# A change to a kernel

A Trainium2 kernel in Tile. Each change is traced through the code before it is run; then its result is given, and at the end why.

## The inputs

The reference program's inputs, by name, type and shape:

~~~text
x: float32 [6250, 256]
src: int32 [100000]
dst: int32 [100000]
edge_weight: float32 [100000]
L0_gnn_W0: float32 [256, 256]
L0_gnn_b0: float32 [256]
L0_gnn_g0: float32 [256]
L0_gnn_beta0: float32 [256]
L0_gnn_W1: float32 [256, 256]
L0_gnn_b1: float32 [256]
L0_gnn_g1: float32 [256]
L0_gnn_beta1: float32 [256]
L0_ffn_Wr: float32 [256, 8]
L0_ffn_br: float32 [8]
L0_ffn_ln_g: float32 [8, 256]
L0_ffn_ln_b: float32 [8, 256]
L0_ffn_W1: float32 [8, 256, 1024]
L0_ffn_b1: float32 [8, 1024]
L0_ffn_W2: float32 [8, 1024, 256]
L0_ffn_b2: float32 [8, 256]
L1_gnn_W_self: float32 [256, 256]
L1_gnn_b_self: float32 [256]
L1_gnn_W_msg: float32 [256, 256]
L1_gnn_b_msg: float32 [256]
L1_gnn_ln_gamma: float32 [256]
L1_gnn_ln_beta: float32 [256]
L1_ffn_attention_mask: float32 [8, 1, 1, 512]
L1_ffn_wr: float32 [256, 1]
L1_ffn_br: float32 [1]
L1_ffn_w1: float32 [256, 1024]
L1_ffn_b1: float32 [1024]
L1_ffn_w2: float32 [1024, 256]
L1_ffn_b2: float32 [256]
~~~

## The kernel

This version passes the check below. Parts that the changes do not touch are left out, as marked.

~~~python
from contextlib import ExitStack
import concourse.bass as bass
import concourse.tile as tile
from concourse import mybir
F32 = mybir.dt.float32
F16 = mybir.dt.float16
I32 = mybir.dt.int32
AF = mybir.ActivationFunctionType
OP = mybir.AluOpType
AX = mybir.AxisListType
PSUM = bass.MemoryType.PSUM
SYNC = mybir.DependencyInfo(mybir.DependencyClass.Sync, mybir.DependencyReason.DATA)
N = 6250
D = 256
E = 100000
P = 128
NB = 49
NPAD = NB * P
SB = 256
NI = 25
R = 18
NR = (E + R - 1) // R
JG = 7
NJG = NB // JG
IC = NI * R
SX = 16.0
SW = 64.0
EPS = 1e-5
FAR = 16384
NE = 8
HID = 1024
TB = 256
REG = NPAD + TB
NBLK = 56
ROW = 2 * D + 8
NPERM = NE * REG + TB
WC1 = 2 * 2 * HID + 24
WCOL = WC1 + 8 * 2 * D + D
C2 = (E + P - 1) // P
KK = N // 2 - 1
LEAD = 7
HOTJ = 5
REST = 42
ATB = 5
PARTS = [0], [1, 2], [3, 4, 5, 6]
PRE = -60
OT = 8
# ... lines 48 to 53 stand in the diff
def bc(ap, shape):
    return ap.to_broadcast(shape)
def bc_rows(ap, n):
    return bass.AP(tensor=ap.tensor, offset=ap.offset, ap=[[0, n], [1, ap.shape[1]]])
class K:
    def __init__(self, ctx, tc, A):
        self.ctx, self.tc, self.nc, self.A = ctx, tc, tc.nc, A
        self.ed, self.lin, self.rows = {}, {}, {}
    def pool(self, name, bufs=1, psum=False):
        if psum:
            return self.tc.tile_pool(name=name, bufs=bufs, space=PSUM)
        return self.tc.tile_pool(name=name, bufs=bufs)
    def consts(self):
        nc = self.nc
        cp = self.cp
        def iota(name, shape, pattern, base, cm, dt):
            f = cp.tile(shape, F32, name=name + "f")
            nc.gpsimd.iota(f, pattern=pattern, base=base, channel_multiplier=cm,
                           allow_small_or_imprecise_dtypes=True)
            if dt == F32:
                return f
            h = cp.tile(shape, F16, name=name)
            nc.vector.tensor_copy(h, f)
            return h
        self.pidx = iota("pidx", [P, 1], [[0, 1]], 0, 1, F32)
        jp = iota("jp", [P, P], [[1, P]], 0, -1, F32)
        self.jblk = iota("jblk", [P, NB], [[1, NB]], 0, 0, F32)
        self.iotaB = iota("iotaB", [P, NBLK], [[1, NBLK]], 0, 0, F32)
        self.identf = cp.tile([P, P], F32, name="identf")
        nc.vector.tensor_scalar(self.identf, jp, 0.0, None, op0=OP.is_equal)
        self.ident = cp.tile([P, P], F16, name="ident")
# ... lines 85 to 95 left out
    def rsqrt(self, out, var, n, eps, scale=1.0):
        nc = self.nc
        t = self.wk.tile([P, n], F32, name=f"rs{n}")
        s2 = 1.0 / (scale * scale)
        nc.vector.tensor_scalar(t, var, s2, eps * s2, op0=OP.mult, op1=OP.add)
        nc.gpsimd.tensor_tensor(out, t, self.mhalf[:, :n], op=OP.pow)
    def norm0(self, g, pool, low):
# ... lines 103 to 107 left out
        st = pool.tile([P, JG, 6], F32, name="st0")
        mv = pool.tile([P, JG, 2], F32, name="mv0")
        for c in range(JG):
            nc.vector.bn_stats(st[:, c, :], xb[:, c, :])
            yield 3
        for c in range(JG):
            nc.vector.bn_aggr(mv[:, c, :], st[:, c, :])
        yield 2
        t = pool.tile([P, JG], F32, name="t0")
        s2 = 1.0 / (SX * SX)
        nc.vector.tensor_scalar(t, mv[:, :, 1], s2, EPS * s2, op0=OP.mult, op1=OP.add)
        rs = pool.tile([P, JG], F32, name="rs0")
        yield 2
        nc.gpsimd.tensor_tensor(rs, t, self.mhalf[:, :JG], op=OP.pow)
        yield 6
        nm = pool.tile([P, JG], F32, name="nm0")
        nc.vector.scalar_tensor_tensor(nm, mv[:, :, 0], -1.0, rs, op0=OP.mult, op1=OP.mult)
        yield 2
        xf = pool.tile([P, JG, D], F32, name="xf", bufs=1)
        for c in range(JG):
            j = g * JG + c
            ap = dict(bias=nm[:, c:c + 1], scale=rs[:, c:c + 1])
            nc.scalar.activation(xf[:, c, :], xb[:, c, :], AF.Identity, **ap)
            nc.scalar.activation(self.x0hl[:, j, 0:D], xb[:, c, :], AF.Identity, **ap)
# ... lines 132 to 134 left out
    def windows(self, pool):
        nc, A = self.nc, self.A
        NH = A["heads"].shape[1]
        hi = pool.tile([P, NH], I32, name="hi")
        nc.sync.dma_start(hi, A["heads"])
        yield
        hb = pool.tile([P, NH], I32, name="hb")
        nc.vector.tensor_scalar(hb, hi, 7, None, op0=OP.arith_shift_right)
        for gs in PARTS:
# ... lines 144 to 155 left out
            idx = pool.tile([P, n], I32, name=f"idx{n}")
# ... lines 157 to 179 left out
    def edges(self, g, pool, late):
# ... lines 181 to 183 left out
        ti = pool.tile([P, JG, R], I32, name="ti")
        tj = pool.tile([P, JG, R], I32, name="tj")
# ... lines 186 to 260 left out
    def split(self, out_hi, out_lo, src, scale, tmp):
        nc = self.nc
        nc.vector.tensor_scalar(out_hi, src, scale, None, op0=OP.mult)
        nc.vector.scalar_tensor_tensor(out_lo, src, scale, out_hi, op0=OP.mult, op1=OP.subtract)
    def lin_weights(self, pool, tmp, name, scale):
# ... lines 266 to 272 left out
        self.split(h[:, :, 0, :], h[:, :, 1, :], f, scale, tmp)
    def row2(self, pool, tmp, names, scale):
# ... lines 275 to 286 left out
        self.split(hi, lo, f, scale, tmp)
# ... lines 288 to 298 left out
    def setup(self, big, tw):
# ... lines 300 to 314 left out
        for n in ("w0t", "w1t"):
            yield from self.lin_weights(big, tw, n, SW)
            yield 6
        for n, s in (("b0", SX * SW), ("b1", SX * SW), ("eb2", SW)):
            yield from self.row2(big if n != "eb2" else tw, tw, [n], s)
# ... lines 320 to 324 left out
        nc.vector.tensor_scalar(t[:, :, 10:12], t[:, :, 10:12], SX, None, op0=OP.mult)
# ... lines 326 to 348 left out
    def p4_pools(self, ctx):
        self.pa = ctx.enter_context(self.pool("pa", 2, True))
        self.p4 = ctx.enter_context(self.pool("p4", 1, True))
        self.px = ctx.enter_context(self.pool("px4", 1, True))
        self.pf = ctx.enter_context(self.pool("pf", 2, True))
        self.py = ctx.enter_context(self.pool("py", 1, True))
        self.w4 = ctx.enter_context(self.pool("w4", 1))
# ... lines 356 to 364 left out
    def build(self, i, g, d, s):
# ... lines 366 to 368 left out
        at = self.wa.tile([P, JG, SB], F16, name="at", bufs=ATB)
        for t in range(JG):
# ... lines 371 to 373 left out
            if t % 2 or t == JG - 1:
                nc.scalar.copy(at[:, t - t % 2:t + 1, 0:w], p[:, 0:t % 2 + 1, 0:w])
            if t == JG - 1:
                nc.sync.dma_start(self.AT[i, :, js, 0:w], at[:, :, 0:w])
            yield at
    def apply(self, i, j, first, last, at, xhl, extra, acc):
        nc = self.nc
        for h in range(min(2, NB - 2 * i)):
            w = at[:, j % JG, h * P:(h + 1) * P]
# ... lines 383 to 403 left out
    def linear(self, uT, W, brow):
        nc = self.nc
        ph = self.bank(1, (D,))
        nc.tensor.matmul(ph, self.ones, brow, start=True, stop=False)
        for k in range(2):
            for a, b in ((0, 0), (0, 1), (1, 0)):
                nc.tensor.matmul(ph, uT[:, a, k, :], W[:, k, b, :], start=False, stop=(k == 1 and a == 1))
        return ph
    def stats(self, ph, eps, s=""):
        nc, wp = self.nc, self.wp
        st = wp.tile([P, 6], F32, name="st" + s)
        mv = wp.tile([P, 2], F32, name="mv" + s)
        nc.vector.bn_stats(st, ph)
        nc.vector.bn_aggr(mv, st)
        t = wp.tile([P, 1], F32, name="ve" + s)
        nc.vector.tensor_scalar(t, mv[:, 1:2], eps, None, op0=OP.add)
        return t, mv
    def spread(self, todo, n, gen, slots):
        for k in slots:
            todo.setdefault(n + k, []).append(gen)
    def run_todo(self, todo, n=None):
        for m in (sorted(todo) if n is None else [n]):
            for f in todo.pop(m, []):
# ... lines 427 to 429 left out
    def graph(self, big, ewx):
        nc = self.nc
        todo = {}
# ... lines 433 to 435 left out
        self.Ew = ew.tile([P, NB, 2 * R], I32, name="Ew")
# ... lines 437 to 442 left out
        tiles = [(p, i, j) for p in range(last + 1) for i in range(NI) for j in parts[p]]
# ... lines 444 to 447 left out
        def steps(gen, k=999):
            for _ in range(k):
# ... lines 450 to 459 left out
        for _ in range(10):
# ... lines 461 to 463 left out
        for _ in self.edges(0, pool, False):
            pass
        self.at(todo, PRE + 4, win)
        self.at(todo, PRE + 5, norm)
        for t in range(JG):
            self.at(todo, PRE + 5 * t, self.bucket(0, t, pool, po, pr0, False))
        for p in range(last):
            k, m = len(PARTS[p + 1]), begin[p + 1] - begin[p]
            for q, g in enumerate(PARTS[p + 1]):
                for t in range(JG):
                    n = begin[p] + (m - REST) * (q * JG + t) // (k * JG)
                    if t == 0:
                        self.at(todo, max(n - 20, -20), self.edges(g, pool, True))
                    self.at(todo, n, self.bucket(g, t, pool, po, pr, True))
                self.at(todo, begin[p] + q * (m - 120) // k, self.norm0(g, n0, nc.gpsimd))
        for n in range(PRE, 0):
            self.tick(todo, n)
        pre.close()
        self.at(todo, 5, self.setup(big, bk.enter_context(self.pool("tw"))))
        ats = {}
        def builds():
            todo = [(i, j // JG) for p, i, j in tiles if j % JG == 0]
            hot = [self.hots(*todo.pop(0))]
            for p, i, j in tiles:
                if j % JG == 0:
                    b = self.build(i, j // JG, *hot.pop())
                if j % JG == HOTJ and todo:
                    hot.append(self.hots(*todo.pop(0)))
# ... lines 492 to 494 left out
        for _ in range(LEAD):
            next(b, None)
        for n, (p, i, j) in enumerate(tiles):
# ... lines 498 to 501 left out
            if j == parts[p][0]:
                acc = [self.pu.tile([P, D + 2], F32, name=f"acc{h}") for h in range(2)]
                for h in range(nt(i)):
                    if p < last:
                        self.at(todo, n + len(parts[p]) + 1 + 3 * h, self.partial(2 * i + h, acc[h], p))
                    else:
                        self.spread(todo, n + len(parts[p]) + 14 * h, self.post_a(2 * i + h, acc[h], True), self.SLOTS_A)
            next(b, None)
            self.apply(i, j, j == parts[p][0], j == parts[p][-1], ats[i, j // JG], self.x0hl, 1, acc)
            self.tick(todo, n)
# ... lines 512 to 514 left out
        def load(k):
            if k < NI * NJG:
                i, g = divmod(k, NJG)
                w = min(SB, NPAD - i * SB)
                at = self.wa.tile([P, JG, SB], F16, name="at", bufs=ATB)
                nc.sync.dma_start(at[:, :, 0:w], self.AT[i, :, g * JG:(g + 1) * JG, 0:w])
                ats[i, g] = at
        for k in range(ATB - 1):
            load(k)
        prep = self.prep_experts()
        for k in range(NI * NB):
            n = n0 + k
            i, j = divmod(k, NB)
            if j == 0:
                acc = [self.pu.tile([P, D + 2], F32, name=f"acc{h}") for h in range(2)]
                for h in range(nt(i)):
                    self.spread(todo, n + NB + 24 * h, self.post_b(2 * i + h, acc[h]), self.SLOTS_B)
            if j % JG == 0:
                load(k // JG + ATB - 1)
            self.apply(i, j, j == 0, j == NB - 1, ats[i, j // JG], self.x1hl, 0, acc)
            self.tick(todo, n)
            if k % 14 == 0:
                next(prep, None)
        while todo:
            n += 1
            self.tick(todo, n)
        for _ in prep:
# ... lines 542 to 547 left out
    def post_a(self, blk, acc, part=False):
# ... lines 549 to 551 left out
        if part:
            pa = [wp.tile([P, D + 1], F32, name="xr", bufs=2 * len(PARTS) - 2) for _ in PARTS[1:]]
# ... lines 554 to 573 left out
        ph = self.linear(uT, self.lin["w0t"], self.rows["b0"])
        yield
        t, mv = self.stats(ph, EPS * (SX * SW) ** 2)
        yield
        rs = wp.tile([P, 1], F32, name="rs")
        nc.gpsimd.tensor_tensor(rs, t, self.mhalf[:, :1], op=OP.pow)
        yield
        hn = wp.tile([P, D], F32, name="hn")
        nc.vector.tensor_scalar(hn, ph, mv[:, 0:1], rs, op0=OP.subtract, op1=OP.mult)
        yield
        nc.gpsimd.tensor_mul(hn, hn, self.g0)
        nc.gpsimd.tensor_add(hn, hn, self.be0)
        yield
        hh = wp.tile([P, D], F32, name="h")
        nc.scalar.activation(hh, hn, AF.Silu)
        nc.scalar.activation(self.x1hl[:, blk, 0:D], hh, AF.Copy, scale=SX)
        hs = wp.tile([P, D], F32, name="hs")
        nc.scalar.activation(hs, hh, AF.Copy, scale=SX)
        nc.gpsimd.tensor_sub(self.x1hl[:, blk, D:2 * D], hs, self.x1hl[:, blk, 0:D])
        nc.sync.dma_start(self.H1F[blk * P:(blk + 1) * P, :], hs)
    def post_b(self, blk, acc):
# ... lines 595 to 610 left out
        ph = self.linear(uT, self.lin["w1t"], self.rows["b1"])
        yield
        t, mv = self.stats(ph, EPS * (SX * SW) ** 2)
        yield
        rs = wp.tile([P, 1], F32, name="rs")
        nc.gpsimd.tensor_tensor(rs, t, self.mhalf[:, :1], op=OP.pow)
        yield
        hn = wp.tile([P, D], F32, name="hn")
        nc.vector.tensor_scalar(hn, ph, mv[:, 0:1], rs, op0=OP.subtract, op1=OP.mult)
        yield
        nc.gpsimd.tensor_mul(hn, hn, self.g1)
        nc.gpsimd.tensor_add(hn, hn, self.be1)
        yield
        hh = wp.tile([P, D], F32, name="h")
        nc.scalar.activation(hh, hn, AF.Silu)
# ... lines 626 to 630 left out
        t, mv = self.stats(x1, EPS, "b")
        yield
        rs = wp.tile([P, 1], F32, name="rsb")
        nc.gpsimd.tensor_tensor(rs, t, self.mhalf[:, :1], op=OP.pow)
        yield
        nm = wp.tile([P, 1], F32, name="nm")
        nc.vector.scalar_tensor_tensor(nm, mv[:, 0:1], -1.0, rs, op0=OP.mult, op1=OP.mult)
        xt = wp.tile([P, D], F32, name="xt")
        nc.scalar.activation(xt, x1, AF.Identity, bias=nm, scale=rs)
        yield
        t, mv = self.stats(xt, EPS, "c")
        rs = wp.tile([P, 1], F32, name="rsc")
        nc.gpsimd.tensor_tensor(rs, t, self.mhalf[:, :1], op=OP.pow)
# ... lines 644 to 648 left out
        xT = wp.tile([P, 2, P], F32, name="xT")
        nc.scalar.copy(xT, pX)
        rs2 = wp.tile([P, 1], F32, name="rs2")
        nc.vector.tensor_scalar(rs2, rs, SX, None, op0=OP.mult)
        nm = wp.tile([P, 1], F32, name="nmc")
        nc.vector.scalar_tensor_tensor(nm, mv[:, 0:1], -1.0, rs2, op0=OP.mult, op1=OP.mult)
        xn = wp.tile([P, D], F32, name="xn")
        nc.scalar.activation(xn, xt, AF.Identity, bias=nm, scale=rs2)
        yield
        pr = self.bank(2, (24,))
        for k in range(2):
            nc.tensor.matmul(pr[:, 0:8], xT[:, k, :], self.Wr[:, k, :], start=(k == 0), stop=(k == 1))
# ... lines 661 to 683 left out
        nc.scalar.activation(th, dl, AF.Tanh, scale=0.5)
# ... lines 685 to 691 left out
        pi = wp.tile([P, 2], I32, name="pi", bufs=3)
# ... lines 693 to 698 left out
        for k in range(2):
            nc.gpsimd.memset(self.spacer, 0.0)
            st = nc.gpsimd.indirect_dma_start(
                out=self.PERM, out_offset=bass.IndirectOffsetOnAxis(ap=pi[:, k:k + 1], axis=0),
                in_=rf, in_offset=None)
            if self.scat and k:
                self.tc.declare_no_dep(st.ins, self.scat[-1].ins, reason="rows of another expert")
            if len(self.scat) > 1:
                self.tc.add_manual_dep(st.ins, self.scat[-2].ins.name, SYNC, reason="one scatter at a time may be open")
            self.scat.append(st)
# ... lines 709 to 729 left out
    def block_map(self, pool, ps):
# ... lines 731 to 733 left out
        ri = pool.tile([P, 8], I32, name="rbi")
# ... lines 735 to 740 left out
        ci = pool.tile([P, 8], I32, name="ci")
# ... lines 742 to 769 left out
        self.ebi = self.cp.tile([P, NBLK], I32, name="ebi")
        nc.vector.tensor_copy(self.ebi, self.ebf)
        self.roi = self.cp.tile([P, NBLK], I32, name="roi")
        nc.vector.tensor_copy(self.roi, ro)
    def experts(self):
        nc, tc = self.nc, self.tc
        W, XR, XT, HH, IDX, WT = {}, {}, {}, {}, {}, {}
        def load(b):
            if b >= NBLK:
                return
            e = nc.sync.value_load(self.ebi[0:1, b:b + 1], min_val=0, max_val=NE - 1)
            r = nc.sync.value_load(self.roi[0:1, b:b + 1], min_val=0, max_val=NE * REG)
            XR[b] = self.wx.tile([P, 2, ROW // 2], F32, name="xrw", bufs=4)
            nc.sync.dma_start(XR[b], self.PERM[bass.ds(r, TB), :].rearrange("(m p) c -> p m c", p=P))
            for n, (o, m) in enumerate(((0, WC1), (WC1, WCOL))):
                w = self.wx.tile([P, (m - o) // 2], F32, name=f"wt{n}", bufs=3)
                W[b, n] = w.bitcast(F16)
                nc.sync.dma_start(w, self.WPK[bass.ds(e, 1), :, o // 2:m // 2].rearrange("e p c -> p (e c)"))
        def turn(b):
# ... lines 789 to 798 left out
            XT[b] = self.wx.tile([P, 2, 2, TB], F16, name="xT", bufs=2)
            gb = W[b, 0][:, 4 * HID + 16:WC1].bitcast(F32)
            xe = self.wx.tile([P, 2, TB], F32, name="xe")
            for k in range(2):
                nc.scalar.activation(xe[:, k, :], pT[:, 0, k, :], AF.Identity, bias=gb[:, 2 + k:3 + k],
                                     scale=gb[:, k:k + 1])
# ... lines 805 to 820 left out
            IDX[b] = self.wx.tile([P, 2], I32, name="ti", bufs=3)
            nc.vector.tensor_scalar(IDX[b], z, -1.0, None, op0=OP.add)
        def hidden(b):
            w = W[b, 0]
            bias = w[:, 4 * HID:WC1].bitcast(F32)
            HH[b] = self.wx.tile([P, 2, 8, TB], F16, name="hh", bufs=2)
            for c in range(0, 8, 2):
                ph = self.ph.tile([P, 2, TB], F32, name="ph")
                hf = self.wx.tile([P, 2, TB], F32, name="hf", bufs=3)
                for d in range(2):
                    n = 0
                    for k in range(2):
                        for a, q in ((0, 0), (0, 1), (1, 0)):
                            o = (k * 2 + q) * HID + (c + d) * P
                            nc.tensor.matmul(ph[:, d, :], w[:, o:o + P], XT[b][:, a, k, :], start=(n == 0), stop=(n == 5))
                            n += 1
                for d in range(2):
                    nc.scalar.activation(hf[:, d, :], ph[:, d, :], AF.Gelu, bias=bias[:, c + d:c + d + 1],
                                         scale=1.0 / (SX * SW))
# ... lines 840 to 844 left out
                py = self.py.tile([P, D], F32, name="py")
# ... lines 846 to 856 left out
        load(0)
        load(1)
        turn(0)
        prep = self.prep4()
        for b in range(NBLK + 1):
            if b < NBLK:
                load(b + 2)
# ... lines 864 to 868 left out
        for _ in prep:
            pass
    def prep4(self):
        nc, A, b4, tw = self.nc, self.A, self.b4, self.tw4
        self.srci = b4.tile([P, C2], I32, name="srci")
        nc.sync.dma_start(self.srci, A["src2"])
        yield
        di = tw.tile([P, C2], I32, name="di")
# ... lines 877 to 886 left out
        self.wrv, self.brv = self.vec(b4, "wrv"), self.vec(b4, "brv")
# ... lines 888 to 890 left out
        yield from self.row2(b4, tw, ["bself", "bmsg"], SX * SW)
        yield
        yield from self.row2(b4, tw, ["fb2"], SW)
# ... lines 894 to 915 left out
        yield from self.flag2(tw)
        self.ws = b4.tile([P, NB], F32, name="ws")
        self.mask = b4.tile([P, NB], F32, name="mask")
    def norm2(self):
        nc = self.nc
        self.wk = self.w2
        for g in range(NB // JG):
# ... lines 923 to 925 left out
            st = self.w2.tile([P, JG, 6], F32, name="st2")
            mv = self.w2.tile([P, JG, 2], F32, name="mv2")
            for c in range(JG):
                nc.vector.bn_stats(st[:, c, :], xb[:, c, :])
                nc.vector.bn_aggr(mv[:, c, :], st[:, c, :])
            rs = self.w2.tile([P, JG], F32, name="rs2")
            self.rsqrt(rs, mv[:, :, 1], JG, EPS, SX)
            nm = self.w2.tile([P, JG], F32, name="nm2")
            nc.vector.scalar_tensor_tensor(nm, mv[:, :, 0], -1.0, rs, op0=OP.mult, op1=OP.mult)
            xf = self.w2.tile([P, JG, D], F32, name="xf2", bufs=2)
            for c in range(JG):
                nc.scalar.activation(xf[:, c, :], xb[:, c, :], AF.Identity, bias=nm[:, c:c + 1], scale=rs[:, c:c + 1])
# ... lines 938 to 948 left out
    def flag2(self, pool):
# ... lines 950 to 954 left out
        for c in range(C2):
# ... lines 956 to 960 left out
            else:
                runs.append([c, c + 1, v])
        for n, (a, b, v) in enumerate(runs):
            nc.gpsimd.memset(lo[:, a:b], float(v[0]))
            nc.gpsimd.memset(hi[:, a:b], float(v[1]))
            if n % 8 == 7:
                yield
        yield
        nc.vector.tensor_tensor(lo, self.dstf, lo, op=OP.is_ge)
        yield
        nc.vector.tensor_tensor(hi, self.dstf, hi, op=OP.is_lt)
        yield
        nc.vector.tensor_mul(lo, lo, hi)
        yield
        nc.vector.tensor_scalar(hi, self.dstf, float(FAR), None, op0=OP.is_equal)
        yield
        nc.vector.tensor_add(lo, lo, hi)
        yield
        nc.vector.tensor_mul(hi, self.w8, self.w8)
        yield
        nc.vector.tensor_scalar(hi, hi, (SU * WMAX) ** 2, None, op0=OP.is_lt)
        yield
        nc.vector.tensor_mul(lo, lo, hi)
        yield
        c = pool.tile([P, 1], F32, name="fc2")
        nc.vector.tensor_reduce(c, lo, op=OP.add, axis=AX.X)
        ch = pool.tile([P, 1], F16, name="fh2")
        nc.vector.tensor_copy(ch, c)
        yield
        pf = self.pk.tile([P, 1], F32, name="pc")
        nc.tensor.matmul(pf, self.ones, ch, start=True, stop=True)
        yield
        self.fl2 = self.cp.tile([P, 1], I32, name="fl2")
# ... lines 994 to 1007 stand in the diff
            nc.vector.tensor_mul(s, s, v)
            yield 1
            nc.vector.scalar_tensor_tensor(out, s, 1.5, y, op0=OP.add, op1=OP.mult)
            yield 1
# ... lines 1012 to 1021 stand in the diff
        assert not todo or min(todo) >= n
        for gen in todo.pop(n, []):
# ... lines 1024 to 1033 stand in the diff
            G = {"g": g, "n": n, "done": 0, "b0": sum(self.GS[:g])}
            blocks += [(G, q) for q in range(n)]
        if agg is not None:
            for j, (G, q) in enumerate(blocks):
                if q == 0:
                    gen = self.group(G)
                    next(gen)
                u = self.w4.tile([P, D], F32, name="u4", bufs=2)
                nc.sync.dma_start(u, agg[j * P:(j + 1) * P, 0:D])
                nc.vector.tensor_scalar(u, u, SU, None, op0=OP.mult)
                for _ in self.post2(G, q, u):
                    pass
                if q == G["n"] - 1:
                    for _ in gen:
                        pass
# ... lines 1049 to 1055 stand in the diff
        wr = wctx.enter_context(self.pool("wr"))
        rng = [self.chunk_range(j) for j in range(NB)]
        raw, ring, todo = {}, {}, {}
        nxt = [0, 0]
        def gathers(upto):
            while nxt[0] < min(upto, C2):
                c = nxt[0]
                raw[c] = wr.tile([P, D], F32, name="raw", bufs=RAW)
                nc.gpsimd.indirect_dma_start(out=raw[c], out_offset=None, in_=self.XN2,
                                             in_offset=bass.IndirectOffsetOnAxis(ap=self.srci[:, c:c + 1], axis=0))
                nxt[0] += 1
        def weighted(upto):
            while nxt[1] < min(upto, C2):
                c = nxt[1]
                gathers(c + RAW)
                t, w, f = wr.tile([P, 2, D], F16, name="rows", bufs=RING), self.w8[:, c:c + 1], raw.pop(c)
                nc.scalar.activation(t[:, 0, :], f, AF.Copy, scale=w)
                nc.vector.scalar_tensor_tensor(t[:, 1, :], f, w, t[:, 0, :], op0=OP.mult, op1=OP.subtract)
                ring[c] = t
                nxt[1] += 1
        hot = {}
        def onehots():
            for j in range(NB):
                lo, hi = rng[j]
                dr = self.w4.tile([P, 32], F16, name="dr", bufs=3)
                nc.vector.tensor_scalar(dr[:, 0:hi - lo], self.dstf[:, lo:hi], float(-P * j), None, op0=OP.add)
                for c0 in range(lo, hi, OT):
                    T = min(OT, hi - c0)
                    d = self.w4.tile([P, P, OT], F16, name="d4", bufs=HOTS + 2)
                    nc.vector.tensor_tensor(d[:, :, 0:T], bc(dr[:, None, c0 - lo:c0 - lo + T], [P, P, T]),
                                            self.iotaO[:, :, 0:T], op=OP.is_equal)
                    hot[j, c0] = d
                    yield
        hots = onehots()
        for _ in range(HOTS):
            next(hots)
        n = 0
        weighted(rng[0][1])
        for j, (G, q) in enumerate(blocks):
            if q == 0:
                gen = self.group(G)
                next(gen)
            lo, hi = rng[j]
# ... lines 1099 to 1104 stand in the diff
            for c in range(lo, hi):
                if (c - lo) % OT == 0:
                    next(hots, None)
                    d = hot.pop((j, c))
                weighted(hi + -(-(nhi - hi) * (c - lo + 1) // (hi - lo)))
                for a in range(2):
                    nc.tensor.matmul(pa, d[:, :, (c - lo) % OT], ring[c][:, a, :], start=(c == lo and a == 0),
                                     stop=(c == hi - 1 and a == 1))
# ... lines 1113 to 1122 stand in the diff
    def post2(self, G, q, agg, wait=1):
        nc, w4 = self.nc, self.w4
        j = G["b0"] + q
        xu = w4.tile([P, 2, D], F32, name="xu4", bufs=2)
        nc.sync.dma_start(xu[:, 0, :], self.XN2[j * P:(j + 1) * P, :])
        yield wait
        nc.scalar.copy(xu[:, 1, :], agg)
        yield 3
        yield from self.acquire("px")
        pT = self.px.tile([P, 4, P], F32, name="pT")
# ... lines 1133 to 1149 stand in the diff
        nc.vector.bn_aggr(G["mv"][:, q, :], G["st"][:, q, :])
        G["done"] += 1
# ... lines 1152 to 1181 stand in the diff
                nc.vector.tensor_tensor(hn[:, i], hn[:, i], bc(w[:, None, :], [P, i.stop - i.start, D]), op=op)
                yield 2
        yield 5
# ... lines 1185 to 1192 stand in the diff
        for q in range(n):
            nc.vector.bn_stats(st[:, q, :], x2[:, q, :])
            yield 1 + q % 2
        for q in range(n):
            nc.vector.bn_aggr(mv[:, q, :], st[:, q, :])
        yield 1
# ... lines 1199 to 1215 stand in the diff
            nc.vector.tensor_tensor(zh[:, i, 1, :], z[:, i], zh[:, i, 0, :], op=OP.subtract)
            yield 2
        sc1 = w4.tile([P, D], F32, name="scr4")
        for q in range(n):
            nc.vector.scalar_tensor_tensor(sc1, z[:, q, :], 1.0 / SX, self.wrv, op0=OP.mult, op1=OP.mult,
                                           accum_out=self.ws[:, b0 + q:b0 + q + 1])
            yield 1 + q % 2
        nc.vector.tensor_scalar(self.ws[:, b0:b0 + n], self.ws[:, b0:b0 + n], self.brv[:, 0:1], None, op0=OP.add)
        wy = w4.tile([P, 4], F32, name="wy4", bufs=3)
        nc.vector.tensor_scalar(wy[:, 0:n], self.ws[:, b0:b0 + n], 1.0 / SW, None, op0=OP.mult)
        G["ws"] = True
        nc.vector.tensor_scalar(rs[:, 0:n], rs[:, 0:n], 1.0 / SX, 1.0, op0=OP.mult, op1=OP.add)
        nc.vector.tensor_scalar(nm[:, 0:n], nm[:, 0:n], 1.0 / SX, None, op0=OP.mult)
        yield 6
        for q in range(n):
            nc.scalar.activation(hn[:, q, :], x2[:, q, :], AF.Identity, bias=nm[:, q:q + 1], scale=rs[:, q:q + 1])
            yield 1
        nc.sync.dma_start(self.BASE[b0 * P:(b0 + n) * P, :].rearrange("(c p) f -> p c f", p=P), h)
        self.locks.remove("chain")
        zT = w4.tile([P, 2, 2, 4 * P], F16, name="zT4")
        yield from self.acquire("ffn")
        for q in range(0, n, 2):
            m = min(2, n - q)
            yield from self.acquire("px")
            pT = self.px.tile([P, 4, P], F32, name="pT").rearrange("p a b -> p (a b)").bitcast(F16)
            pT = pT.rearrange("p (a k c) -> p a k c", a=2, k=2)
            for e in range(m):
                for a in range(2):
                    for k in range(2):
                        nc.tensor.transpose(pT[:, a, k, e * P:(e + 1) * P], zh[:, q + e, a, k * P:(k + 1) * P], self.ident)
            yield 2
# ... lines 1247 to 1252 stand in the diff
        for c in range(10):
            if c < 8:
                pf[c] = self.pf.tile([P, 4 * P], F32, name="pf4")
                m = 0
                for k in range(2):
                    for a, b in ((0, 0), (0, 1), (1, 0)):
                        nc.tensor.matmul(pf[c][:, 0:N4], self.F1[:, k, b, c * P:(c + 1) * P], zT[:, a, k, 0:N4],
                                         start=(m == 0), stop=(m == 5))
# ... lines 1261 to 1266 stand in the diff
                hf[c - 1] = w4.tile([P, 4 * P], F32, name="hf4", bufs=2)
                act = dict(bias=self.fb1[:, c - 1:c], scale=1.0 / sc)
                nc.scalar.activation(hf[c - 1][:, 0:N4], pf[c - 1][:, 0:N4], AF.Gelu_apprx_tanh, **act)
                nc.scalar.activation(hh[:, 0, c - 1, 0:N4], pf[c - 1][:, 0:N4], AF.Gelu_apprx_tanh, **act)
            yield self.pace(1)
        yield self.pace(2)
        for q in range(n):
            py = self.py.tile([P, D], F32, name="py4")
            nc.tensor.matmul(py, self.ones, self.rows["fb2"], start=True, stop=False)
            for c in range(8):
                for a, b in ((0, 0), (0, 1), (1, 0)):
                    nc.tensor.matmul(py, hh[:, a, c, q * P:(q + 1) * P], self.F2[:, c, b, :], start=False,
# ... lines 1279 to 1284 stand in the diff
        self.locks.remove("ffn")
        G["y"] = True
    def select(self, pool, psum, ready):
        nc = self.nc
        big = -3.0e38
        shl = pool.tile([P, 8, 15], I32, name="shl")
        i16 = pool.tile([P, 15], I32, name="si16")
        nc.gpsimd.iota(i16, pattern=[[1, 15]], base=1, channel_multiplier=0)
        for r in range(8):
            nc.vector.tensor_scalar(shl[:, r, :], i16, 28 - 4 * r, None, op0=OP.logical_shift_left)
        def to_float(bits, key, n):
            s = pool.tile([P, n], I32, name=f"sb{n}")
            nc.vector.tensor_scalar(s, key, 31, -1, op0=OP.arith_shift_right, op1=OP.bitwise_xor)
            nc.vector.tensor_scalar(s, s, -2 ** 31, None, op0=OP.bitwise_or)
            nc.vector.tensor_tensor(bits, s, key, op=OP.bitwise_xor)
        th0 = pool.tile([P, 15], I32, name="sth0")
        to_float(th0, shl[:, 0, :], 15)
        one = pool.tile([P, NB], F32, name="sone")
        nc.vector.memset(one, 1.0)
        v = pool.tile([P, 1], F32, name="sv")
        nc.vector.tensor_scalar(v, self.pidx, float(N - (NB - 1) * P), None, op0=OP.is_lt)
        nb = pool.tile([P, 1], F32, name="snb")
        nc.vector.tensor_scalar(nb, v, -big, big, op0=OP.mult, op1=OP.add)
        while not ready():
            yield 1
        self.tail = False
        w = pool.tile([P, NB], F32, name="sws")
        nc.vector.tensor_copy(w, self.ws)
        last = w[:, NB - 1:NB]
        nc.vector.tensor_scalar(last, last, v, nb, op0=OP.mult, op1=OP.add)
        kb = pool.tile([P, 1], I32, name="skb")
        full = [P, 15, NB]
        for r in range(8):
# ... lines 1318 to 1320 left out
            else:
                th = pool.tile([P, 15], I32, name="sth")
# ... lines 1323 to 1333 left out
            mi = pool.tile([P, 1], I32, name="smi")
# ... lines 1335 to 1338 left out
            else:
                nc.vector.scalar_tensor_tensor(kb, mi, sh, kb, op0=OP.logical_shift_left, op1=OP.bitwise_xor)
            yield TAIL[1]
        t = kb.bitcast(F32)
        gt = pool.tile([P, NB], F32, name="sgt")
        nc.vector.tensor_scalar(gt, w, t, None, op0=OP.is_gt)
        eq = pool.tile([P, NB], F16, name="seq")
        nc.vector.tensor_scalar(eq, w, t, None, op0=OP.is_equal)
        c1 = pool.tile([P, 1], F32, name="sc1")
        nc.vector.tensor_reduce(c1, gt, op=OP.add, axis=AX.X)
        c2 = pool.tile([P, 1], F16, name="sc2")
        nc.vector.tensor_copy(c2, c1)
        pc = psum()
        nc.tensor.matmul(pc[:, 63:64], self.ones, c2, start=True, stop=True)
        need = pool.tile([P, 1], F32, name="sneed")
        nc.vector.tensor_scalar(need, pc[:, 63:64], -1.0, float(KK), op0=OP.mult, op1=OP.add)
        pe = psum()
        nc.tensor.matmul(pe[:, 0:NB], self.ones, eq, start=True, stop=True)
        inc = pool.tile([P, NB], F32, name="sinc")
        nc.vector.tensor_tensor_scan(inc, one, pe[:, 0:NB], 0.0, OP.mult, OP.add)
        nc.vector.tensor_tensor(inc, inc, pe[:, 0:NB], op=OP.subtract)
        pr = psum()
        nc.tensor.matmul(pr[:, 0:NB], self.stri, eq, start=True, stop=True)
        nc.vector.tensor_tensor(inc, inc, pr[:, 0:NB], op=OP.add)
        ok = pool.tile([P, NB], F32, name="sok2")
        nc.vector.tensor_scalar(ok, inc, need, None, op0=OP.is_lt)
        nc.vector.tensor_mul(ok, ok, eq)
        nc.vector.tensor_add(self.mask, gt, ok)
        self.selected = True
    def finish(self, pool, ready, done):
        nc, out = self.nc, self.A["out"]
# ... lines 1370 to 1389 stand in the diff
                nc.scalar.activation(yw[:, c, :], yw[:, c, :], AF.Copy, scale=m[:, c:c + 1])
            nc.gpsimd.tensor_scalar(yw[:, 3, :], yw[:, 3, :], m[:, 3:4], None, op0=OP.mult)
            nc.gpsimd.tensor_tensor(bs[:, 3, :], yw[:, 3, :], bs[:, 3, :], op=OP.add)
            for c in range(4, JG):
                nc.vector.scalar_tensor_tensor(bs[:, c, :], yw[:, c, :], m[:, c:c + 1], bs[:, c, :], op0=OP.mult, op1=OP.add)
            nc.vector.tensor_tensor(bs[:, 0:3, :], yw[:, 0:3, :], bs[:, 0:3, :], op=OP.add)
            n = min(N - g * JG * P, JG * P)
            q = n // P
            r0 = g * JG * P
# ... lines 1399 to 1405 stand in the diff
            z = q.tile([P, 10, 260], F32, name="z")
            nc.vector.memset(z, 0.0)
            for c in range(5):
                nc.sync.dma_start(self.AGG[c * 10 * P:(c + 1) * 10 * P, :].rearrange("(c p) f -> p c f", p=P), z)
            trash = q.tile([P, 1], F32, name="trash")
            nc.vector.tensor_scalar(trash, self.pidx, float(NPAD), None, op0=OP.add)
            with tc.For_i(0, C2 * P, P) as e:
                ri = q.tile([P, 1], I32, name="ri")
                ci = q.tile([P, 1], I32, name="ci")
                nc.sync.dma_start(ri, self.A[row][bass.ds(e, P), :])
                nc.sync.dma_start(ci, self.A[col][bass.ds(e, P), :])
                g = q.tile([P, 260], F32, name="g")
                nc.vector.memset(g, 1.0)
                off = bass.IndirectOffsetOnAxis(ap=ci[:, 0:1], axis=0)
                nc.gpsimd.indirect_dma_start(out=g[:, 0:D], out_offset=None, in_=table, in_offset=off)
                if weighted:
                    w = q.tile([P, 1], F32, name="w")
                    nc.sync.dma_start(w, self.A["wf"][bass.ds(e, P), :])
                    nc.vector.tensor_scalar(g[:, 0:D], g[:, 0:D], w[:, 0:1], None, op0=OP.mult)
                cur = q.tile([P, 260], F32, name="cur")
                nc.gpsimd.indirect_dma_start(out=cur, out_offset=None, in_=self.AGG,
                                             in_offset=bass.IndirectOffsetOnAxis(ap=ri[:, 0:1], axis=0))
                rf = q.tile([P, 1], F32, name="rf")
                nc.vector.tensor_copy(rf, ri)
                pt = ps.tile([P, P], F32, name="spt")
                nc.tensor.transpose(pt, rf.to_broadcast([P, P]), self.identf)
                eq = q.tile([P, P], F32, name="eq")
                nc.vector.tensor_scalar(eq, pt, rf[:, 0:1], None, op0=OP.is_equal)
                pv = ps.tile([P, 260], F32, name="spv")
                nc.tensor.matmul(pv[:, 0:D + 1], eq, g[:, 0:D + 1], start=True, stop=True)
                nc.vector.tensor_add(cur[:, 0:D + 1], cur[:, 0:D + 1], pv[:, 0:D + 1])
# ... lines 1437 to 1443 left out
                oi = q.tile([P, 1], I32, name="oi")
# ... lines 1445 to 1447 left out
    def slow_posts(self, post):
        for b in range(NB):
            acc = self.wp.tile([P, D + 1], F32, name="sacc")
            self.nc.sync.dma_start(acc, self.AGG[b * P:(b + 1) * P, 0:D + 1])
            for _ in post(b, acc):
                pass
def body(tc, A):
    with ExitStack() as ctx:
# ... lines 1456 to 1470 left out
        with ExitStack() as c1:
# ... lines 1472 to 1477 left out
            k.fl1 = cp.tile([P, 1], I32, name="fl1")
# ... lines 1479 to 1503 left out
        with ExitStack() as c1:
            b4 = k.b4 = c1.enter_context(k.pool("b4"))
            with ExitStack() as c2:
# ... lines 1507 to 1512 left out
                k.ph = c2.enter_context(k.pool("phx", 4, True))
# ... lines 1514 to 1530 left out
def layout(inputs):
# ... lines 1532 to 1540 left out
    tail = np.concatenate([np.zeros((P, R), src.dtype), np.full((P, R), FAR, dst.dtype)], 1)
    a["win"] = np.concatenate([win, tail], 0)
# ... lines 1543 to 1565 left out
    a["wrv"], a["brv"] = np.ascontiguousarray(g("L1_ffn_wr").T), g("L1_ffn_br")[None]
# ... lines 1567 to 1570 left out
def kernel(**inputs):
    import numpy as _np
    import concourse.bacc as _bacc
    from concourse.bass_utils import run_bass_kernel_spmd as _run
# ... lines 1575 to 1585 left out
~~~

## The check

Each version is built for the chip and then run in the instruction-level simulator with its race detector on. The run must end, and the outputs must be finite and agree with the reference within bounds. A version can fail by a data race, a semaphore race, a deadlock, NaN or inf, wrong values, a read of memory that it has not written, or a refusal by the build. The simulator fills memory that was never written with NaN and refuses most reads of bytes that still belong to an earlier tile. Tile gives a tile its slot at its first write; tiles of one tag take their slots in the order in which the code first writes them, while other ready work may be reordered; a deadlock over slots is found when the kernel is built.

## Change 1, to the kernel above

~~~diff
--- before.py
+++ after.py
@@ -48,6 +48,9 @@
 RING = 56
 RAW = 16
 TAIL = 2, 8
+PH = 2
+HOLD = 4
+FIN = 3
 HOTS = 2
 SU = 8.0
 WMAX = 30.0
@@ -994,14 +997,14 @@
         nc.vector.tensor_scalar(self.fl2, pf, float(C2 * P), None, op0=OP.is_equal)
     def rsq(self, out, v, n):
         nc = self.nc
-        i = self.w4.tile([P, n], I32, name=f"rqi{n}")
+        i = self.w4.tile([P, n], I32, name=f"rqi{n}", bufs=2)
         nc.vector.tensor_scalar(i, v.bitcast(I32), 1, None, op0=OP.arith_shift_right)
         yield 1
         nc.vector.tensor_scalar(i, i, -1.0, float(0x5F3759DF), op0=OP.mult, op1=OP.add)
         nc.vector.tensor_scalar(v, v, -0.5, None, op0=OP.mult)
         yield 1
         y = i.bitcast(F32)
-        s = self.w4.tile([P, n], F32, name=f"rqs{n}")
+        s = self.w4.tile([P, n], F32, name=f"rqs{n}", bufs=2)
         for _ in range(3):
             nc.vector.tensor_mul(s, y, y)
             yield 1
@@ -1012,10 +1015,13 @@
             y = out
     def pace(self, d):
         return d * (TAIL[0] if self.tail else 1)
-    def acquire(self, name):
-        while name in self.locks:
+    def held(self):
+        while self.hold:
             yield 1
-        self.locks.add(name)
+    def acquire(self, name, n=1):
+        while self.locks.count(name) >= n:
+            yield 1
+        self.locks.append(name)
     def at(self, todo, n, gen):
         todo.setdefault(n, []).append(gen)
     def tick(self, todo, n):
@@ -1024,10 +1030,10 @@
             d = next(gen, None)
             if d:
                 self.at(todo, n + d, gen)
-    GS = [4] * 11 + [3, 2]
+    GS = [4] * 10 + [3, 2, 2, 2]
     def part4(self, agg=None):
         nc = self.nc
-        self.locks, self.ph_owner, self.tail, self.selected = set(), None, False, False
+        self.locks, self.tail, self.hold, self.selected = [], False, False, False
         psum = lambda: self.pa.tile([P, D], F32, name="pa4")[:, 0:64]
         blocks = []
         for g, n in enumerate(self.GS):
@@ -1049,7 +1055,7 @@
             for _ in self.select(self.w4, psum, lambda: True):
                 pass
             with self.pool("fs") as fs:
-                for _ in self.finish(fs, lambda: True, lambda: True):
+                for _ in self.finish(fs, lambda: True, lambda g: True):
                     pass
             return
         wctx = ExitStack()
@@ -1099,6 +1105,7 @@
             nhi = rng[j + 1][1] if j + 1 < NB else C2
             pa = self.pa.tile([P, D], F32, name="pa4")
             end = n + hi - lo
+            self.hold = j >= NB - HOLD
             self.at(todo, n, self.post2(G, q, pa, hi - lo + 2))
             if q == G["n"] - 1:
                 self.at(todo, end + 12, gen)
@@ -1113,10 +1120,11 @@
                 self.tick(todo, n)
                 n += 1
         wctx.close()
-        self.tail = True
+        self.tail, self.hold = True, False
+        done = lambda g: all(G.get("y") for G, q in blocks[g * JG:(g + 1) * JG])
         with self.pool("fs") as fs:
             self.at(todo, n, self.select(self.w4, psum, lambda: all(G.get("ws") for G, q in blocks)))
-            self.at(todo, n, self.finish(fs, lambda: self.selected, lambda: all(G.get("y") for G, q in blocks)))
+            self.at(todo, n, self.finish(fs, lambda: self.selected, done))
             while todo:
                 self.tick(todo, n)
                 n += 1
@@ -1133,17 +1141,21 @@
         for k in range(4):
             nc.tensor.transpose(pT[:, k, :], xu[:, k // 2, k % 2 * P:k % 2 * P + P], self.identf)
         yield 3
+        yield from self.acquire("xT", 2)
         xT = w4.tile([P, 4, P], F32, name="xT4", bufs=2)
         nc.scalar.copy(xT, pT)
         self.locks.remove("px")
         yield 4
-        while self.ph_owner not in (None, G["g"]):
+        if q % 2 == 0:
+            yield from self.acquire("ph", PH)
+            G["ph"].append(self.p4.tile([P, 2, D], F32, name="ph4", bufs=PH))
+        while len(G["ph"]) <= q // 2:
             yield 1
-        self.ph_owner = G["g"]
-        ph = G["ph"][:, q, :]
+        ph = G["ph"][q // 2][:, q % 2, :]
         nc.tensor.matmul(ph, self.ones, self.rows["bself"], start=True, stop=False, skip_group_check=True)
         for k in range(4):
             nc.tensor.matmul(ph, xT[:, k, :], self.Wsm[:, k, :], start=False, stop=(k == 3), skip_group_check=True)
+        self.locks.remove("xT")
         yield 5
         nc.vector.bn_stats(G["st"][:, q, :], ph)
         yield 2
@@ -1152,30 +1164,32 @@
     def group(self, G):
         nc, w4 = self.nc, self.w4
         n, b0 = G["n"], G["b0"]
-        G["ph"] = self.p4.tile([P, 4, D], F32, name="ph4")
-        G["st"] = w4.tile([P, 4, 6], F32, name="st4")
-        G["mv"] = w4.tile([P, 4, 2], F32, name="mv4")
+        G["ph"] = []
+        G["st"] = w4.tile([P, 4, 6], F32, name="st4", bufs=3)
+        G["mv"] = w4.tile([P, 4, 2], F32, name="mv4", bufs=3)
         yield
         half = [slice(q, min(q + 2, n)) for q in range(0, n, 2)]
         sc = SX * SW
         while G["done"] < n:
             yield 1
-        yield from self.acquire("chain")
-        x2 = w4.tile([P, 4, D], F32, name="x2g")
+        yield from self.acquire("chain", 2)
+        x2 = w4.tile([P, 4, D], F32, name="x2g", bufs=2)
         nc.sync.dma_start(x2[:, 0:n, :], self.X1F[b0 * P:(b0 + n) * P, :].rearrange("(c p) f -> p c f", p=P))
-        v = w4.tile([P, 4], F32, name="v4")
+        v = w4.tile([P, 4], F32, name="v4", bufs=2)
         nc.vector.tensor_scalar(v[:, 0:n], G["mv"][:, 0:n, 1], EPS * sc * sc, None, op0=OP.add)
         yield 1
-        rs = w4.tile([P, 4], F32, name="r4")
+        rs = w4.tile([P, 4], F32, name="r4", bufs=2)
         yield from self.rsq(rs[:, 0:n], v[:, 0:n], n)
-        nm = w4.tile([P, 4], F32, name="nm4")
+        nm = w4.tile([P, 4], F32, name="nm4", bufs=2)
         nc.vector.scalar_tensor_tensor(nm[:, 0:n], G["mv"][:, 0:n, 0], -1.0, rs[:, 0:n], op0=OP.mult, op1=OP.mult)
         yield 2
-        hn = w4.tile([P, 4, D], F32, name="hn4")
+        hn = w4.tile([P, 4, D], F32, name="hn4", bufs=2)
         for q in range(n):
-            nc.scalar.activation(hn[:, q, :], G["ph"][:, q, :], AF.Identity, bias=nm[:, q:q + 1], scale=rs[:, q:q + 1])
+            nc.scalar.activation(hn[:, q, :], G["ph"][q // 2][:, q % 2, :], AF.Identity, bias=nm[:, q:q + 1],
+                                 scale=rs[:, q:q + 1])
+            if q % 2 or q == n - 1:
+                self.locks.remove("ph")
             yield 1
-        self.ph_owner = None
         yield 1
         for i in half:
             for w, op in ((self.gam, OP.mult), (self.bet, OP.add)):
@@ -1185,8 +1199,8 @@
         h = hn[:, 0:n, :]
         nc.scalar.activation(h, h, AF.Gelu)
         yield 4
-        st = w4.tile([P, 4, 6], F32, name="st5")
-        mv = w4.tile([P, 4, 2], F32, name="mv5")
+        st = w4.tile([P, 4, 6], F32, name="st5", bufs=2)
+        mv = w4.tile([P, 4, 2], F32, name="mv5", bufs=2)
         for i in half:
             nc.vector.tensor_tensor(x2[:, i], x2[:, i], hn[:, i], op=OP.add)
             yield 2
@@ -1199,17 +1213,18 @@
         s2 = 1.0 / (SX * SX)
         nc.vector.tensor_scalar(v[:, 0:n], mv[:, 0:n, 1], s2, EPS * s2, op0=OP.mult, op1=OP.add)
         yield 1
-        rs = w4.tile([P, 4], F32, name="r5")
+        rs = w4.tile([P, 4], F32, name="r5", bufs=2)
         yield from self.rsq(rs[:, 0:n], v[:, 0:n], n)
-        nm = w4.tile([P, 4], F32, name="nm5")
+        nm = w4.tile([P, 4], F32, name="nm5", bufs=2)
         nc.vector.scalar_tensor_tensor(nm[:, 0:n], mv[:, 0:n, 0], -1.0, rs[:, 0:n], op0=OP.mult, op1=OP.mult)
         yield 10
-        z = w4.tile([P, 4, D], F32, name="z4")
+        z = w4.tile([P, 4, D], F32, name="z4", bufs=2)
         zz = z[:, 0:n, :]
         for q in range(n):
             nc.scalar.activation(z[:, q, :], x2[:, q, :], AF.Identity, bias=nm[:, q:q + 1], scale=rs[:, q:q + 1])
             yield 1
-        zh = w4.tile([P, 4, 2, D], F16, name="zh4", bufs=2)
+        yield from self.acquire("zh", 3)
+        zh = w4.tile([P, 4, 2, D], F16, name="zh4", bufs=3)
         nc.scalar.copy(zh[:, 0:n, 0, :], zz)
         yield 2
         for i in half:
@@ -1247,6 +1262,7 @@
             nc.scalar.copy(zT[:, :, :, q * P:(q + m) * P], pT[:, :, :, 0:m * P])
             self.locks.remove("px")
             yield 1
+        self.locks.remove("zh")
         N4 = n * P
         hh = w4.tile([P, 2, 8, 4 * P], F16, name="hh4")
         pf, hf = {}, {}
@@ -1261,6 +1277,7 @@
                         m += 1
                         if m == 3:
                             yield self.pace(2)
+                            yield from self.held()
             if c >= 2:
                 nc.vector.tensor_sub(hh[:, 1, c - 2, 0:N4], hf[c - 2][:, 0:N4], hh[:, 0, c - 2, 0:N4])
             if 1 <= c < 9:
@@ -1279,6 +1296,7 @@
                                      stop=(c == 7 and a == 1))
                 if c % 2:
                     yield self.pace(2)
+                    yield from self.held()
             y = w4.tile([P, D], F32, name="yw4", bufs=2)
             nc.scalar.activation(y, py, AF.Copy, scale=wy[:, q:q + 1])
             nc.sync.dma_start(self.YW[(b0 + q) * P:(b0 + q + 1) * P, :], y)
@@ -1370,20 +1388,21 @@
         t = {}
         def load(g):
             rows = slice(g * JG * P, (g + 1) * JG * P)
-            bs = pool.tile([P, JG, D], F32, name=f"bs{g}")
+            bs = pool.tile([P, JG, D], F32, name=f"bs{g % (NJG - 1)}")
             nc.sync.dma_start(bs, self.BASE[rows, :].rearrange("(c p) f -> p c f", p=P))
-            yw = pool.tile([P, JG, D], F32, name=f"yw{g}")
+            yw = pool.tile([P, JG, D], F32, name=f"yw{g % (NJG - 1)}")
             nc.sync.dma_start(yw, self.YW[rows, :].rearrange("(c p) f -> p c f", p=P))
             t[g] = bs, yw
-        for g in range(NJG - 2):
-            yield 12
-            load(g)
-        while not (ready() and done()):
-            yield 1
-        for g in range(NJG):
-            if g == 0:
-                load(NJG - 2)
-                load(NJG - 1)
+        g = 0
+        while g < NJG:
+            k = len(t)
+            if k < NJG - (g == 0) and done(k):
+                load(k)
+                yield 1 if ready() else 12
+                continue
+            if g == k or not ready():
+                yield 1
+                continue
             bs, yw = t[g]
             m = self.mask[:, g * JG:(g + 1) * JG]
             for c in range(3):
@@ -1399,7 +1418,8 @@
             nc.sync.dma_start(out[r0:r0 + q * P, :].rearrange("(c p) f -> p c f", p=P), bs[:, 0:q, :])
             if n % P:
                 nc.sync.dma_start(out[r0 + q * P:r0 + n, :], bs[0:n % P, q, :])
-            yield 1
+            g += 1
+            yield FIN
     def slow_agg(self, row, col, table, weighted):
         nc, tc = self.nc, self.tc
         with self.pool("sl", 1) as q, self.pool("slp", 1, True) as ps:
~~~

### Trace

1. The hunks, in order.
 - Constants `PH = 2`, `HOLD = 4`, `FIN = 3`.
 - `rsq`: tags `rqi{n}`, `rqs{n}` get two slots.
 - `held()` is new; `acquire(name, n)` counts entries in a list.
 - `GS` becomes ten 4s, then 3, 2, 2, 2; `locks`, `hold` are initialised; `ph_owner` goes.
 - Slow-path `finish` gets a one-argument lambda.
 - Main loop sets `self.hold`; `done(g)` becomes per seven blocks.
 - `post2`: counted locks "xT" (2) and "ph" (2); `ph4` becomes `[P, 2, D]` with 2 slots.
 - `group`: list `G["ph"]`, `st4`/`mv4` with 3 slots, "chain" count 2, chain tiles with 2 slots, "zh" count 3 with 3 slots.
 - FFN loops: `held()` after two yields, and "zh" removed after the transposes.
 - `finish`: six tag pairs instead of seven, load and compute interleaved.

2. GS. 10*4+3+2+2+2 = 49 = NB. Groups 0 to 9 hold blocks 0 to 39; group 10 has 40 to 42, group 11 has 43, 44, group 12 has 45, 46, group 13 has 47, 48. `b0` is `sum(self.GS[:g])`, so it follows.

3. PSUM space. Old `ph4`: 4*256*4 = 4096 B, two banks. New: 2048 B, one bank, times 2 slots, again two. With `pa4` 2, `pT` 1, `pf4` 2 and `py4` 1 the sum is 8 banks, unchanged.

4. Accumulation in `ph4`. Blocks q = 0 and 1 share one bank. Does block 1's `start=True` damage block 0? The Trainium skill (PSUM) says such a start clears bits of the whole bank but not data. Block 0's five matmuls are emitted with no yield between them, and TensorE matmuls finish in order, so its sum is complete. `bn_stats` of block 0 against block 1's matmul is one bank on two engines; Tile serializes that within the tensor. For n = 3, tile 1 has only half 0 written, and `G["ph"][q // 2][:, q % 2, :]` reads only q = 2 there. Closed.

5. Lock pairs. "ph": n = 4 acquires at q = 0, 2 and removes at q = 1, 3; n = 3 acquires at 0, 2 and removes at 1 and 2 (`q == n - 1`); n = 2 acquires at 0 and removes at 1. "xT" is removed after the matmuls that read it. "zh" is removed after the transposes that read it; "chain" and "ffn" once each. No `remove` lacks its entry. Odd q waits on `len(G["ph"]) <= q // 2`, which even q satisfies in the same step as its acquire.

6. Can the locks form a cycle? `post2` now holds "px" while waiting for "xT"; "xT" holders may wait for "ph"; "ph" is freed by a group after "chain"; "chain" holders may wait for "zh"; a "zh" holder needs "ffn" and then "px". On paper that is a ring. It closes only if three groups hold "zh", two more holding "chain" wait for "zh", and another still owns "ph" while further posts arrive.

7. Timing of that ring. `dr` is 32 wide and C2/NB is about 16, so a block lasts between about 16 and 32 ticks. A post passes wait, 3, 3, 4, 5, 2 and finishes about 19 ticks after its block ends. Chain to `ph` release is about 1+11+2+4 = 18 ticks, so a full group releases `ph` near end+37. The next group's q = 0 wants it near end+12 plus one block and can wait a few ticks. Its q = 1 arrives a block later, after the release. Does q = 0 of the next group overtake q = 2 of its own predecessor? Posts start one block apart, and q = 2 asked two blocks earlier; a newcomer would need that long a stall to overtake. None arises in the steady state.

8. The hold. It starts at j = 45 and only stops yields in the two FFN loops, after "zh" and "px" have gone back. The frozen group is then about 9, on a 25-tick estimate. Groups 10, 11 and 12 may hold the three "zh" entries, and group 13 is the only remaining one. "chain" has two entries, so group 13's wait holds "chain" but no post is left behind it to hold "px". After block 48 the line `self.tail, self.hold = True, False` resumes the FFN. Six backed-up groups are not available after block 45, so the ring stays open. At shorter blocks the backlog could be one group deeper; there also the ffn owner past its transposes needs no lock.

9. Slots in the chain. With two groups alive, `x2g`, `v4`, `r4`, `nm4`, `hn4`, `st5`, `mv5`, `r5`, `nm5`, `z4` all have two slots and their last reads precede `self.locks.remove("chain")`: the `BASE` DMA of `h` is the line before. `rqi`/`rqs` are used one per group at a time, so two suffice. `st4` lasts until its `bn_aggr`, `mv4` until `nm4`. `xT4` has 2 slots under a count of 2; `zh4` 3 under 3.

10. `scr4` kept one slot. Two groups in that loop together would make the second wait for the first's remaining writes. Those write other columns of `ws`, and the groups are at least two blocks apart while the loop lasts six ticks. No cycle.

11. `wy4` kept three slots. Could four be live? Yes: the frozen FFN owner plus three "zh" holders. The fourth write then waits for `nc.scalar.activation(y, py, AF.Copy, scale=wy[:, q:q + 1])` of the oldest group, emitted later. Does that reader depend on the fourth `wy`? It needs `py`, `hh4`, `pf4`, `yw4` and its own `wy`, all earlier in their tags. Only the young group's own output scaling needs the fourth `wy`. The wait ends, since other ready work may pass.

12. `pf4` and `py4` paused mid-accumulation. `held()` may stop after m = 3 with a bank half summed. Matmuls emitted meanwhile go to `pa4`, `pT`, `ph4`, in other banks, so no start clears those bits. Closed.

13. Slow path. Posts for a group run first: "ph" reaches 2 at q = 2, not more, and the group then drains and frees both. `hold` is False there. `lambda g: True` fits the call `done(k)`, and everything is already emitted.

14. `finish`. At g = 0 loads run k = 0 to 5, since the limit is 6. At g = 0, k = 6: if not `ready()`, yield; else compute g = 0, g becomes 1, and load(6) is allowed once `done(6)`. It reuses tags `bs0`, `yw0`, whose last readers, for `bs0` the output DMA of g = 0, are emitted before it. Slot release orders it after them. g = k yields until the load comes; k = 7, g = 7 ends the loop. `G["y"]` is set after all `YW` writes of a group, and `BASE` earlier, so every load follows its producers. `ready` needs only `ws`, so `select` never waits on `finish`.

15. SBUF. Growth in `w4`: `x2g`, `hn4`, `z4`, `zh4` give 4*4096 = 16384 B plus below 1 KiB of small tiles. `fs` shrinks by 2*7168 = 14336 B, so the tail grows by under 3 KiB. While `wr` is open instead, it holds 16*1024+56*1024 = 73728 B against the new `fs` of 86016 B, so the tail is still the larger. The total cannot be formed from the printed lines.

16. Weighing. The riskiest new access is the reuse of `ph4` slots between overlapping groups, closed by `self.locks.remove("ph")` after the last `activation` on each tile. The lock ring of step 6 needs a backlog that the group spacing does not supply, and the small SBUF growth is an unseen remainder. No certain fault stands; the forecast is a pass.

Verdict before the run: it passes the check (chance of passing: 80 in 100).

### Result

The version deadlocked.

~~~text
DeadlockException: Deadlock detected!
Tile py4_57343 (needed by I-57344, InstMatmult from kernel.py::1292) is waiting for a slot of tag 'py4' (without tag= or offset=, a tile's tag is its name) of pool 'py' (bufs=1); all of that tag's slots are held by py4_57280.
Tile wy4_57299 (needed by I-57300, InstTensorScalarPtr from kernel.py::1240) is waiting for a slot of tag 'wy4' (without tag= or offset=, a tile's tag is its name) of pool 'w4' (bufs=3); all of that tag's slots are held by wy4_56250, wy4_56892, wy4_57120.
If the tiles on a line above must be live at the same time, raise bufs= for their tag or give some of them another tag.
  line 1602, in kernel: with tile.TileContext(nc) as tc:
~~~

## Trying a fix

Two lines stand in the message. `py4_57343` waits for the one `py` slot, held by `py4_57280`, whose last reader is an `activation` with a `wy` scale. `wy4_57299` finds all three `wy4` slots held by `wy4_56250`, `wy4_56892` and `wy4_57120`. Step 11 counted these four but called the wait harmless. Three "zh" holders plus the FFN owner past its transposes keep four `wy` alive. `I-57300` on VectorE waits for scalings emitted later. The `rs` and `nm` updates follow it, ScalarE's `hn` activations need those, and the `py` evacuation likely stands behind them, so the `py` slot and the oldest `wy` are never freed. A repair needs a fourth `wy4` slot. Lowering the "zh" count would undo the wanted overlap, and more `py4` slots would leave `wy4` short.

~~~diff
--- before.py
+++ after.py
@@ -1237,5 +1237,5 @@
             yield 1 + q % 2
         nc.vector.tensor_scalar(self.ws[:, b0:b0 + n], self.ws[:, b0:b0 + n], self.brv[:, 0:1], None, op0=OP.add)
-        wy = w4.tile([P, 4], F32, name="wy4", bufs=3)
+        wy = w4.tile([P, 4], F32, name="wy4", bufs=4)
         nc.vector.tensor_scalar(wy[:, 0:n], self.ws[:, b0:b0 + n], 1.0 / SW, None, op0=OP.mult)
         G["ws"] = True
~~~

Each group takes "zh" before it writes `wy4` and gives "ffn" back after its last read, so at most 3 + 1 = 4 are live and no first write waits for a reader emitted later. The slot adds 16 bytes per partition before padding, so space is hardly a risk. The single `scr4` slot is left, as groups enter that loop further apart than it lasts. A second deadlock hidden behind this one, or the unseen SBUF total, remains possible. Chance of passing: 83 in 100.

The patched version passed the check.

The run confirms that a fourth `wy4` slot ends the deadlock for the check, and that no second one was hidden; the patched version was not run on a chip. It does not prove the blocking through `rs`, `nm` and `hn`, which the try marks as likely. The patch cures the fault, keeps the locks and the hold, and gives up only a little SBUF space. No other printed place has to be mended.

## Why change 1 failed

The rule that decides the case is a count: a tag is sure to be free of such a wait if it has as many slots as tiles that can be live at once, or if the releasing reader always comes earlier in the code than the next first write. "zh" limits the `zh4` tiles, but a `wy` outlives "zh" and is needed until its group's last output. So the bound is the "zh" count plus one FFN owner.

Before the change `wy4` also had three slots, but "chain" admitted one group at a time and nothing froze the FFN. No lock bounded `wy4` there either; pacing kept the count down.

On a chip. The build stops while the instructions are being ordered, so no program exists and nothing reaches a chip.

The trace in hindsight. Step 11 went wrong. It reached the right place, "the frozen FFN owner plus three "zh" holders", and then closed it with "The wait ends, since other ready work may pass". It followed only data needs and assumed that a write without a slot delays nothing else. It had noted that the releasing reader is "emitted later" and did not weigh it. That work may be reordered does not guarantee that this release gets ahead.

Step 8 had already put a frozen group beside three "zh" holders, so four against three was in hand. Step 16 is therefore also wrong where it ranks `ph4` as riskiest and says "No certain fault stands". The counts in steps 2 and 3 hold, and the patched version bears out the space that step 15 could not total. The trace named no second fault, and the run showed none.

To carry over. When locks are widened or a consumer is paused, count the live tiles of every tag in the affected code, above all those whose `bufs` stayed the same, up to each tile's last reader. If the count exceeds the slots and the releasing reader is emitted after the waiting write, do not rely on reordering to end the wait.
